# A change to a kernel

A Trainium2 kernel in raw Bass. Each change is traced through the code before it is run; then its result is given, and at the end why.

## The inputs

The reference program's inputs, by name, type and shape:

~~~text
x: float32 [4, 256, 256]
ctx_512: float32 [4, 256, 64]
g_xattn: float32 [2]
g_ffn: float32 [2]
L0_xattn_Wq: float32 [64, 64]
L0_xattn_Wk: float32 [64, 64]
L0_xattn_gamma_raw: float32 []
L0_ffn_gate_w: float32 [64, 256]
L0_ffn_w13: float32 [64, 256, 256]
L0_ffn_w2: float32 [64, 256, 128]
L1_xattn_Wq: float32 [256, 256]
L1_xattn_Wkv_expand: float32 [512, 64]
L1_xattn_Wout: float32 [256, 256]
L1_ffn_gate_w: float32 [8, 256]
L1_ffn_w_gate: float32 [8, 128, 256]
L1_ffn_w_up: float32 [8, 128, 256]
L1_ffn_w_down: float32 [8, 256, 128]
L1_ffn_sh_gate: float32 [256, 256]
L1_ffn_sh_up: float32 [256, 256]
L1_ffn_sh_down: float32 [256, 256]
L1_ffn_se_gate_w: float32 [1, 256]
~~~

## The kernel

This version passes the check below. Parts that the changes do not touch are left out, as marked.

~~~python
from contextlib import ExitStack
import concourse.bass as bass
from concourse import mybir
F32 = mybir.dt.float32
BF16 = mybir.dt.bfloat16
I32 = mybir.dt.int32
F32R = mybir.dt.float32r
ACT = mybir.ActivationFunctionType
ALU = mybir.AluOpType
AX = mybir.AxisListType
ds = bass.ds
P = 128
B, N, D = 4, 256, 256
DC = 64
T = B * N
TT = T // P
BT = N // P
KC = D // P
E0, TOP0 = 64, 8
I0 = 128
CAP = 192
CLASSES = ((0, 192), (11, 160), (35, 128))
SP_ = CAP // 2
SLOTS = E0 * CAP
SLOTS_OUT = sum([size for first, size in CLASSES if e >= first][-1] for e in range(E0))
SKIP = 65536.0
RING = 8
ORING = 4
KTH = int(N * 0.3)
ROUNDS = (KTH + 7) // 8
NH, HD = 16, 16
HP = 32
HG, GH = NH * HP // P, P // HP
HS = 64
UNITS = NH * HS // P
E1 = 8
NF = E1 + 2
EPS = 1e-5
RSQRT_GUESS = float(0x5F3759DF)
NEWTON = 3
NORM_STEPS = 2 * BT + 2 + 3 * NEWTON
LOWEST = -3.0e38
POW_AT = 2
SIM_SCALE = 1.0 / 16.0
HEAD_SCALE = HD ** -0.5
class Steps:
    def __init__(self, eng, sem):
        self.eng, self.sem, self.n = eng, sem, 0
    def done(self, ins):
        self.n += 1
        ins.then_inc(self.sem, 1)
    def wait(self, behind=0):
        self.eng.wait_ge(self.sem, self.n - behind)
    def end(self):
        self.wait()
        self.eng.sem_clear(self.sem)
        self.n = 0
def gated_block(nc, xs, ys, x, ctxT, raw, wqk0, gate0, wexp, wq1, wk1, wv1, wo1, gate1, wgu1, wd1, spread, cf, cb, out):
    with ExitStack() as ctx:
        def sb(name, shape, dt=F32):
            return ctx.enter_context(nc.sbuf_tensor(name, shape, dt))
        def sem(name):
            return ctx.enter_context(nc.semaphore(name))
        X = sb("X", [P, TT, D])
        CT = sb("CT", [DC, T])
        WQK0 = sb("WQK0", [DC, 2, P])
        GATE0 = sb("GATE0", [P, KC, E0])
        WQ1 = sb("WQ1", [P, KC, KC, P])
        WK1 = sb("WK1", [DC, KC, P])
        WV1 = sb("WV1", [DC, D])
        WO1 = sb("WO1", [P, KC, D])
        GATE1 = sb("GATE1", [P, KC, E1 + 1])
        with ExitStack() as early:
            WGU1 = early.enter_context(nc.sbuf_tensor("WGU1", [P, NF, KC, 2, P], F32))
        PP = sb("PP", [P, 2 * GH, N + P])
        XH = sb("XH", [P, KC, N], F32R)
        XL = sb("XL", [P, KC, N], F32R)
        XB3 = sb("XB3", [P, KC * N])
        PAST = sb("PAST", [P, NF * KC * 2 * P - 2 * GH * (N + P) - 3 * KC * N])
        WD1 = sb("WD1", [P, NF, D])
        SPREADB = sb("SPREADB", [P, 4, UNITS // KC, P], BF16)
        CF = sb("CF", [P, P + NH + BT * E0 + E0 + 1])
        ident, sel_head = CF[:, 0:P], CF[:, P:P + NH]
        slot_base = CF[:, P + NH:P + NH + BT * E0].rearrange("p (t e) -> p t e", t=BT)
        expert_row, expert_col = CF[:, P + NH + BT * E0:P + NH + BT * E0 + E0], CF[:, P + NH + BT * E0 + E0:]
        CB = sb("CB", [P, 6, P], BF16)
        numbersb = CB[:, 5, :]
        identb, mask_qk, mask_kq, before, onesb = (CB[:, i, :] for i in range(5))
        RAW = sb("RAW", [P, 5])
        SC = sb("SC", [P, 8])
        X1 = sb("X1", [P, TT, D])
        MOE = sb("MOE", [P, TT, D])
        K8 = sb("K8", [P, TT, TOP0])
        IDX = sb("IDX", [P, TT, TOP0], I32)
        IDXG = sb("IDXG", [P, TT, TOP0], I32)
        W8 = sb("W8", [P, TT, TOP0])
        with ExitStack() as early:
            def sb_early(name, shape, dt=F32):
                return early.enter_context(nc.sbuf_tensor(name, shape, dt))
            XNT = sb_early("XNT", [P, KC, T])
            XNA = sb_early("XNA", [P, TT, D])
            C0 = sb_early("C0", [P, TT, E0])
            KEY = sb_early("KEY", [P, TT, E0])
            C0M = sb_early("C0M", [P, TT, E0])
            C0X = sb_early("C0X", [P, TT, E0])
            WR = sb_early("WR", [P, RING, 3 * D])
            XE = sb_early("XE", [P, RING, 2, D])
            XTE = sb_early("XTE", [P, 2, KC, CAP])
            SGE = sb_early("SGE", [P, 2, CAP])
            HE = sb_early("HE", [P, 2, CAP])
            OE = sb_early("OE", [P, ORING, 2, D])
            KEY2 = sb_early("KEY2", [P, TT, E0])
            CKR = sb_early("CKR", [P, E0])
            CKC = sb_early("CKC", [P, 2])
            ROW = sb_early("ROW", [P, 3, E0])
            OH = sb_early("OH", [P, E0], BF16)
            DG = sb_early("DG", [P, E0], BF16)
            ORD = sb_early("ORD", [P, E0], I32)
        KP = sb("KP", [P, 2, KC, N], F32R)
        QP = sb("QP", [P, 2, KC, N], F32R)
        SPREAD = sb("SPREAD", [P, 4, UNITS // KC, P], F32R)
        SEL = sb("SEL", [P, NH, P], F32R)
        KS = sb("KS", [P, UNITS, N], F32R)
        QS = sb("QS", [P, UNITS, 2, N], F32R)
        WGH = sb("WGH", [P, NF, KC, 2, P], F32R)
        WGL = sb("WGL", [P, NF, KC, 2, P], F32R)
        QK = sb("QK", [P, 2, N])
        SIM = sb("SIM", [P, BT, N])
        TH = sb("TH", [P, BT, N])
        WORK = sb("WORK", [P, BT, N])
        TOP = sb("TOP", [P, BT, 8])
        AM = sb("AM", [P, BT, N])
        BASE = sb("BASE", [P, BT, N])
        XW = sb("XW", [P, BT, D])
        XN = sb("XN", [P, BT, D])
        ST = sb("ST", [P, BT, 6])
        MV = sb("MV", [P, BT, 2])
        RS = sb("RS", [P, BT, 8])
        STX = sb("STX", [P, TT, 6])
        MVX = sb("MVX", [P, TT, 2])
        RSX = sb("RSX", [P, TT, 8])
        XB = sb("XB", [P, KC, N])
        MINUS_HALF = sb("MINUS_HALF", [P, TT])
        LR = sb("LR", [P, BT, E0])
        MB = sb("MB", [P, TT, E0], BF16)
        FM = sb("FM", [P, 3])
        FLAG = sb("FLAG", [P, 1], I32)
        EQ = sb("EQ", [P, TOP0, E0])
        L8 = sb("L8", [P, BT, 8])
        SM = sb("SM", [P, TT, 4])
        GB = sb("GB", [P, BT, TOP0, D])
        WE = WR
        ZERO = GB[:, 0, :, :].rearrange("p j d -> p (j d)")
        SG = GB[:, 0, 0:4, :].rearrange("p (q k) n -> p q (k n)", q=2)
        HH = GB[:, 0, 4:8, :].rearrange("p (q k) n -> p q (k n)", q=2)
        ODD = GB[:, 1, 0:6, :].rearrange("p (s k) n -> p s (k n)", s=3).rearrange("p s (t n) -> p s t n", t=BT)
        SIMS, THS, BASES = ((first[:, :, :], ODD[:, i, :, :]) for i, first in enumerate((SIM, TH, BASE)))
        CTB = sb("CTB", [DC, N])
        X2, X3, FA, OUT, SG1, H1, XR = BASE, SIM, TH, WORK, AM, XW, QK
        XN3 = EQ.rearrange("p j e -> p (j e)").rearrange("p (t d) -> p t d", t=BT)
        XF = X[:, :, :].rearrange("p t d -> p (t d)")
        OS = XF[:, 0:HG * N].rearrange("p (g n) -> p g n", g=HG)
        ONT = XF[:, HG * N:HG * N + BT * D].rearrange("p (t d) -> p t d", t=BT)
        ON = XF[:, HG * N + BT * D:].rearrange("p (k n) -> p k n", k=KC)
        VA = sb("VA", [P, BT, NH, HP])
        NM = sb("NM", [P, BT, NH])
        NMP = sb("NMP", [P, BT, 2, NH], F32R)
        MT = sb("MT", [P, N + P], F32R)
        RD = sb("RD", [P, BT, NH])
        G14 = sb("G14", [P, BT, 16])
        G14R = sb("G14R", [P, BT, 16])
        TP = sb("TP", [P, BT, 8])
        T8 = sb("T8", [P, BT, 8])
        EG = sb("EG", [P, BT, 16])
        ZP = sb("ZP", [P, 1])
        CM = sb("CM", [P, BT, E1 + 1])
        GS = sb("GS", [P, BT, 8])
        PS = ctx.enter_context(nc.psum_tensor("PS", [P, 8, 512], F32))
        def bank(i, **dims):
            shape = PS[:, i, :]
            return shape
        psQK = PS[:, 0, :].rearrange("p (a n) -> p a n", a=2)
        psS = PS[:, 1, :].rearrange("p (a n) -> p a n", a=2)
        psT = PS[:, 2, :].rearrange("p (a n) -> p a n", a=2)
        psX = PS[:, 3, :].rearrange("p (a n) -> p a n", a=2)
        psL = PS[:, 4, 0:BT * E0].rearrange("p (a n) -> p a n", a=BT)
        psR = PS[:, 5, 0:BT * E0].rearrange("p (a n) -> p a n", a=BT)
        psN = PS[:, 6, 0:E0]
        psC = PS[0:E0, 7, 0:1]
        psOrder, psPlace = PS[:, 7, E0:2 * E0], PS[:, 7, 2 * E0:3 * E0]
        psXE = [PS[:, i, 0:KC * CAP].rearrange("p (k n) -> p k n", k=KC) for i in range(2)]
        psGE = [PS[:, 2 + i, 0:2 * CAP].rearrange("p (a n) -> p a n", a=2) for i in range(2)]
        psOE = [PS[:, 4 + i, :].rearrange("p (r n) -> p r n", r=2) for i in range(2)]
        psKc = PS[:, 3, :].rearrange("p (a n) -> p a n", a=2)
        psQc = PS[:, 4, :].rearrange("p (a n) -> p a n", a=2)
        psK = PS[:, 0:4, :].rearrange("p b (g n) -> p (b g) n", g=2)
        psQ = psK
        ps1 = PS[:, 0:4, :].rearrange("p (s h) c -> p s h c", s=2)
        psM = PS[0:2 * NH, 0, 0:N]
        ps2 = PS[:, 0:3, :]
        psO = PS[:, 3:5, :].rearrange("p b (g n) -> p (b g) n", g=2)
        psOT = PS[:, 0:2, :].rearrange("p t (h c) -> p t h c", h=NH)
        psNT = PS[:, 2, :].rearrange("p (a n) -> p a n", a=2)
        psY = psV = psX2 = psX3 = PS[:, 4, :].rearrange("p (a n) -> p a n", a=2)
        psG = PS[:, 4, 0:BT * (E1 + 1)].rearrange("p (a n) -> p a n", a=BT)
        psGU = PS[:, 5:7, :].rearrange("p s (a n) -> p s a n", a=2)
        psW = PS[:, 7, :].rearrange("p (a n) -> p a n", a=2)
        names = """loaded_ctx loaded_x loaded_raw loaded_gate0 loaded_l1 tanh_done scalars_done
            projected qk_copied scores_done sim_copied th_ready masked summed xn_ready xn_flipped
            xnt_copied logits_done max_ready exp_done dve_scalar dve_mix act_mix x1_kept
            stats_ready rs_ready coef_ready base_ready var_ready rsx_ready half_set eps_added
            gu_done silu_done h_done o_done o_used
            zero_set zeroed mask_ready ranked idx_ready scattered counted order_set order_done order_ready flag_ready w8_ready
            all_stored general_done gb_used xt_flipped xt_copied gue_done silue_done he_done oe_done oe_copied dve_w8
            e_ctx e_spread e_wh e_wl e_zeros e_xh e_xl e_va e_xr e_x3 e_xn e_flip e_xt e_k e_v e_q e_hi_k e_hi_q e_lo_k e_lo_q e_k_spread e_q_spread e_ks e_qs e_s1 e_max e_nm e_flipmax e_mt
            e_set e_s2 e_exp e_av e_os e_ot e_ont e_nt e_on e_y e_xn3 e_flip3 e_xt3 e_gate e_gmax e_gexp
            e_gu e_silu e_h e_down e_acc e_out dve_l1 pool_set stored""".split()
        S = {n: sem(n) for n in names}
        w_loaded = [sem(f"w_loaded{i}") for i in range(2)]
        wr_loaded = [sem(f"wr_loaded{i}") for i in range(RING)]
        xe_loaded = [sem(f"xe_loaded{i}") for i in range(RING)]
        oe_stored = [sem(f"oe_stored{i}") for i in range(ORING)]
        gathered = [[sem(f"gathered{i}_{j}") for j in range(TOP0)] for i in range(BT)]
        def cap(place):
            return [size for first, size in CLASSES if place >= first][-1]
        def out_row(place):
            return sum(cap(e) for e in range(place))
        def parts_of(place):
            parts = 1 if cap(place) <= P else 2
            return parts, cap(place) // parts
        def expert_steps(eng, step):
            for e in range(13):
                step(0, e)
            with eng.Fori(0, 2) as turn:
                for u in range(RING):
                    step(turn, 13 + u)
            for e in range(29, 37):
                step(0, e)
            with eng.Fori(0, 3) as turn:
                for u in range(RING):
                    step(turn, 37 + u)
            for e in range(61, E0):
                step(0, e)
        def uses(turn, place, ring):
            return turn * (RING // ring) + place // ring
        def reused(turn, place, ring):
            return place >= ring or not isinstance(turn, int)
        block = ctx.enter_context(nc.Block())
        @block.sync
        def _(sp):
            sp.dma_start(RAW[:, :], raw.to_broadcast([P, 5])).then_inc(S["loaded_raw"], 16)
            sp.dma_start(CT[:, :], ctxT).then_inc(S["loaded_ctx"], 16)
            sp.dma_start(WQK0[:, :, :], wqk0).then_inc(S["loaded_ctx"], 16)
            sp.dma_start(X[:, :, :], x.rearrange("(t p) d -> p t d", p=P)).then_inc(S["loaded_x"], 16)
            sp.dma_start(CF[:, :], cf).then_inc(S["loaded_gate0"], 16)
            sp.dma_start(GATE0[:, :, :], gate0).then_inc(S["loaded_gate0"], 16)
            sp.dma_start(CB[:, :, :], cb).then_inc(S["loaded_gate0"], 16)
            sp.wait_ge(S["zero_set"], 1)
            for i in range(SLOTS // (8 * P)):
                sp.dma_start(xs[i * 8 * P:(i + 1) * 8 * P, :].rearrange("(p r) d -> p (r d)", p=P), ZERO)\
                  .then_inc(S["zeroed"], 16)
            for dst, src in ((WQ1[:, :, :, :], wq1), (WK1[:, :, :], wk1), (WV1[:, :], wv1), (WO1[:, :, :], wo1),
                             (GATE1[:, :, :], gate1), (SPREADB[:, :, :, :], spread), (WGU1[:, :, :, :, :], wgu1), (WD1[:, :, :], wd1)):
                sp.dma_start(dst, src).then_inc(S["loaded_l1"], 16)
            sp.wait_ge(S["order_ready"], 1)
            def expert(e):
                return sp.value_load(ORD[0:1, e:e + 1], min_val=0, max_val=E0 - 1)
            def load_weights(e, n):
                sp.dma_start(WR[:, e % RING, :], wexp[ds(n * P, P), :]).then_inc(wr_loaded[e % RING], 16)
            def load_slots(e, n):
                parts, rows = parts_of(e)
                sp.dma_start(XE[0:rows, e % RING, 0:parts, :], xs[ds(n * CAP, cap(e)), :].rearrange("(p r) d -> p r d", r=parts))\
                  .then_inc(xe_loaded[e % RING], 16)
            first = [expert(e) for e in range(RING)]
            for e in range(RING):
                load_weights(e, first[e])
            sp.wait_ge(S["scattered"], 16 * TT * TOP0)
            for e in range(RING):
                load_slots(e, first[e])
            for e in range(RING, E0):
                n = expert(e)
                sp.wait_ge(S["oe_done"], e - RING + 1)
                load_slots(e, n)
                load_weights(e, n)
            for i in range(ORING):
                sp.wait_ge(oe_stored[i], 16 * len(range(i, E0, ORING)))
            sp.sem_inc(S["all_stored"], 1)
            sp.wait_ge(S["flag_ready"], 1)
            with sp.If(sp.value_load(FLAG[0:1, 0:1])):
                sp.wait_ge(S["he_done"], E0)
                for s in range(2):
                    sp.dma_start(WE[:, s, :], wexp[s * P:(s + 1) * P, :]).then_inc(w_loaded[s], 16)
                with sp.Fori(1, E0 // 2) as i:
                    for s in range(2):
                        sp.wait_ge(S["o_done"], (i * 2 + s - 1) * TT)
                        sp.dma_start(WE[:, s, :], wexp[ds(i * (2 * P) + s * P, P), :]).then_inc(w_loaded[s], 16)
            with sp.Fori(0, B) as b:
                sp.wait_ge(S["e_out"], b + 1)
                sp.dma_start(out[ds(b * N, N), :].rearrange("(t p) d -> p t d", p=P), OUT[:, :, :]).then_inc(S["stored"], 16)
            sp.wait_ge(S["stored"], 16 * B)
        @block.gpsimd
        def _(pool):
            nc.gpsimd.memset(ZERO, 0.0).then_inc(S["zero_set"], 1)
            nc.gpsimd.memset(MINUS_HALF[:, :], -0.5).then_inc(S["half_set"], 1)
            pool.wait_ge(S["half_set"], 1)
            pool.wait_ge(S["stats_ready"], 1)
            nc.gpsimd.tensor_scalar(RSX[:, :, 3:4], MVX[:, :, 1:2], EPS, None, ALU.add).then_inc(S["eps_added"], 1)
            pool.wait_ge(S["eps_added"], 1)
            nc.gpsimd.tensor_tensor(RSX[:, :, 0:1], RSX[:, :, 3:4], MINUS_HALF[:, :].unsqueeze(2), ALU.pow).then_inc(S["rsx_ready"], 1)
            nc.gpsimd.memset(VA[:, :, :, :], 0.0).then_inc(S["pool_set"], 1)
            pool.wait_ge(S["pool_set"], 1)
            nc.gpsimd.memset(VA[:, :, :, HD:HD + 1], 1.0).then_inc(S["pool_set"], 1)
            nc.gpsimd.memset(MOE[:, :, :], 0.0).then_inc(S["pool_set"], 1)
            nc.gpsimd.memset(G14[:, :, :], 1.0e30).then_inc(S["pool_set"], 1)
            nc.gpsimd.memset(TP[:, :, :], 1.0e30).then_inc(S["pool_set"], 1)
            def norm_scale(b):
                pool.wait_ge(S["var_ready"], b + 1)
                nc.gpsimd.tensor_scalar(RS[:, :, 3:4], MV[:, :, 1:2], EPS, None, ALU.add).then_inc(S["eps_added"], 1)
                pool.wait_ge(S["eps_added"], b + 2)
                nc.gpsimd.tensor_tensor(RS[:, :, 0:1], RS[:, :, 3:4], MINUS_HALF[:, 0:BT].unsqueeze(2), ALU.pow).then_inc(S["rs_ready"], 1)
            norm_scale(0)
            pool.wait_ge(S["zeroed"], 16 * (SLOTS // (8 * P)))
            for t in range(TT):
                pool.wait_ge(S["xn_ready"], t // BT + 1)
                pool.wait_ge(S["idx_ready"], t // BT + 1)
                for j in range(TOP0):
                    if t % BT == BT - 1 and j == POW_AT and t // BT + 1 < B:
                        norm_scale(t // BT + 1)
                    pool.indirect_dma_start(out=xs, out_offset=bass.IndirectOffsetOnAxis(ap=IDX[:, t, j:j + 1], axis=0),
                                            in_=XNA[:, t, :], in_offset=None, bounds_check=SLOTS - 1, oob_is_err=False)\
                        .then_inc(S["scattered"], 16)
            pool.wait_ge(S["pool_set"], 5)
            nc.gpsimd.tensor_copy(CTB[:, :], CT[:, 0:N]).then_inc(S["e_ctx"], 1)
            pool.wait_ge(S["all_stored"], 1)
            pool.wait_ge(S["general_done"], 1)
            def gather(t):
                for j in range(TOP0):
                    pool.indirect_dma_start(out=GB[:, t % BT, j, :], out_offset=None, in_=ys,
                                            in_offset=bass.IndirectOffsetOnAxis(ap=IDXG[:, t, j:j + 1], axis=0),
                                            bounds_check=SLOTS_OUT - 1, oob_is_err=False).then_inc(gathered[t % BT][j], 16)
            for b in range(B):
                for i in range(BT):
                    if b:
                        pool.wait_ge(S["gb_used"], b * BT + i - BT + 1)
                    gather(b * BT + i)
                if b:
                    pool.wait_ge(S["e_v"], b)
                    nc.gpsimd.tensor_copy(CTB[:, :], CT[:, b * N:(b + 1) * N]).then_inc(S["e_ctx"], 1)
        @block.tensor
        def _(pe):
            mm = nc.tensor.matmul
            pe.wait_ge(S["loaded_ctx"], 32)
            def scores(b):
                pe.wait_ge(S["qk_copied"], b)
                for a in range(2):
                    last = mm(psQK[:, a, :], WQK0[:, a, :], CT[:, b * N:(b + 1) * N], start=True, stop=True)
                last.then_inc(S["projected"], 1)
                pe.wait_ge(S["qk_copied"], b + 1)
                pe.wait_ge(S["sim_copied"], b)
                for t in range(BT):
                    last = mm(psS[:, t, :], QK[:, 0, t * P:(t + 1) * P], QK[:, 1, :], start=True, stop=True)
                last.then_inc(S["scores_done"], 1)
            def mix(b):
                pe.wait_ge(S["base_ready"], b + 1)
                pe.wait_ge(S["x1_kept"], b)
                for t in range(BT):
                    mm(psT[:, t, :], ident, BASES[b % 2][:, t, :], start=True, stop=False)
                    if t == 0:
                        pe.wait_ge(S["masked"], b + 1)
                    mm(psT[:, t, :], ident, AM[:, t, :], start=False, stop=False)
                    for c in range(BT):
                        last = mm(psT[:, t, c * P:(c + 1) * P], AM[:, c, t * P:(t + 1) * P], ident, start=False, stop=(c == BT - 1))
                last.then_inc(S["summed"], 1)
            def logits(b):
                pe.wait_ge(S["xn_ready"], b + 1)
                pe.wait_ge(S["xnt_copied"], b)
                for k in range(KC):
                    for t in range(BT):
                        last = nc.tensor.transpose(psX[:, k, t * P:(t + 1) * P], XNA[:, b * BT + t, k * P:(k + 1) * P], ident)
                last.then_inc(S["xn_flipped"], 1)
                pe.wait_ge(S["xnt_copied"], b + 1)
                pe.wait_ge(S["mask_ready"], b)
                pe.wait_ge(S["exp_done"], b)
                for t in range(BT):
                    for k in range(KC):
                        last = mm(psL[:, t, :], XNT[:, k, (b * BT + t) * P:(b * BT + t + 1) * P], GATE0[:, k, :], start=(k == 0), stop=(k == KC - 1))
                last.then_inc(S["logits_done"], 1)
            def ranks(b):
                pe.wait_ge(S["mask_ready"], b + 1)
                pe.wait_ge(S["idx_ready"], b)
                for t in range(BT):
                    n = b * BT + t
                    for m in range(n):
                        mm(psR[:, t, :], onesb, MB[:, m, :], start=(m == 0), stop=False)
                    last = mm(psR[:, t, :], before, MB[:, n, :], start=(n == 0), stop=True)
                last.then_inc(S["ranked"], 1)
            scores(0)
            scores(1)
            pe.wait_ge(S["loaded_gate0"], 48)
            for b in range(B):
                mix(b)
                logits(b)
                ranks(b)
                if b + 2 < B:
                    scores(b + 2)
            for n in range(TT):
                last = mm(psN, onesb, MB[:, n, :], start=(n == 0), stop=(n == TT - 1))
            for n in range(TT):
                last = mm(psC, MB[:, n, :], onesb[:, 0:1], start=(n == 0), stop=(n == TT - 1))
            last.then_inc(S["counted"], 1)
            pe.wait_ge(S["order_set"], 1)
            mm(psOrder, numbersb[0:E0, :], OH[0:E0, :], start=True, stop=True)
            mm(psPlace, onesb[0:E0, :], DG[0:E0, :], start=True, stop=True).then_inc(S["order_done"], 1)
            def flip(turn, place):
                e = turn * RING + place
                parts, rows = parts_of(place)
                pe.wait_ge(xe_loaded[place % RING], uses(turn, place, RING) * 16 + 16)
                if reused(turn, place, 2):
                    pe.wait_ge(S["xt_copied"], e - 1)
                for k in range(KC):
                    for r in range(parts):
                        last = nc.tensor.transpose(psXE[place % 2][:, k, r * rows:(r + 1) * rows],
                                                   XE[0:rows, place % RING, r, k * P:(k + 1) * P], ident[0:rows, 0:rows])
                last.then_inc(S["xt_flipped"], 1)
            def gate_up(turn, place):
                e = turn * RING + place
                pe.wait_ge(S["xt_copied"], e + 1)
                pe.wait_ge(wr_loaded[place % RING], uses(turn, place, RING) * 16 + 16)
                if reused(turn, place, 2):
                    pe.wait_ge(S["he_done"], e - 1)
                W13 = WR[:, place % RING, 0:2 * D].rearrange("p (k a c) -> p k a c", k=KC, a=2)
                for a in range(2):
                    for k in range(KC):
                        last = mm(psGE[place % 2][:, a, 0:cap(place)], W13[:, k, a, :], XTE[:, place % 2, k, 0:cap(place)], start=(k == 0), stop=(k == KC - 1))
                last.then_inc(S["gue_done"], 1)
            def down_slots(turn, place):
                e = turn * RING + place
                pe.wait_ge(S["he_done"], e + 1)
                if reused(turn, place, 2):
                    pe.wait_ge(S["oe_copied"], e - 1)
                parts, rows = parts_of(place)
                for r in range(parts):
                    last = mm(psOE[place % 2][0:rows, r, :], HE[:, place % 2, r * rows:(r + 1) * rows], WR[:, place % RING, 2 * D:3 * D],
                              start=True, stop=True)
                last.then_inc(S["oe_done"], 1)
            def step(turn, place):
                if place + 1 < E0:
                    flip(turn, place + 1)
                gate_up(turn, place)
                if place:
                    down_slots(turn, place - 1)
            flip(0, 0)
            expert_steps(pe, step)
            down_slots(0, E0 - 1)
            def all_tokens():
                with pe.Fori(0, E0 // 2) as i:
                    for s in range(2):
                        pe.wait_ge(w_loaded[s], (i + 1) * 16)
                        W13 = WE[:, s, 0:2 * D].rearrange("p (k a c) -> p k a c", k=KC, a=2)
                        W2 = WE[:, s, 2 * D:3 * D]
                        for q in range(2):
                            pe.wait_ge(S["h_done"], (i * 2 + s) * 2 + q)
                            for a in range(2):
                                for k in range(KC):
                                    last = mm(PS[:, a, :], W13[:, k, a, :], XNT[:, k, q * 512:(q + 1) * 512],
                                              start=(k == 0), stop=(k == KC - 1))
                            last.then_inc(S["gu_done"], 1)
                            pe.wait_ge(S["h_done"], (i * 2 + s) * 2 + q + 1)
                            for t in range(4):
                                n = q * 4 + t
                                if n < 4:
                                    pe.wait_ge(S["o_used"], (i * 2 + s) * TT + (n + 1) - 1)
                                else:
                                    pe.wait_ge(S["o_used"], (i * 2 + s) * TT + n - 3)
                                mm(PS[:, 4 + t, 0:D], HH[:, q, t * P:(t + 1) * P], W2,
                                   start=True, stop=True).then_inc(S["o_done"], 1)
            pe.wait_ge(S["flag_ready"], 1)
            with pe.If(pe.value_load(FLAG[0:1, 0:1])):
                all_tokens()
            pe.wait_ge(S["loaded_l1"], 16 * 8)
            pe.wait_ge(S["oe_copied"], E0)
            pe.wait_ge(S["pool_set"], 5)
            pe.wait_ge(S["general_done"], 1)
            def spread(dst, part, which):
                for g in range(UNITS):
                    for i in range(2):
                        last = mm(dst[:, g, :], SPREAD[:, which + i, g % (UNITS // KC), :], part[:, i, g // (UNITS // KC), :],
                                  start=(i == 0), stop=(i == 1))
                return last
            def keys(b):
                pe.wait_ge(S["e_ctx"], b + 1)
                for m in range(KC):
                    last = mm(psKc[:, m, :], WK1[:, m, :], CTB[:, :], start=True, stop=True)
                last.then_inc(S["e_k"], 1)
            def spread_keys(b):
                pe.wait_ge(S["e_spread"], 1)
                pe.wait_ge(S["e_lo_k"], b + 1)
                spread(psK, KP, 0).then_inc(S["e_k_spread"], 1)
            def values(b):
                for t in range(BT):
                    last = mm(psV[:, t, :], CTB[:, t * P:(t + 1) * P], WV1[:, :], start=True, stop=True)
                last.then_inc(S["e_v"], 1)
            def down(f, c):
                pe.wait_ge(S["e_h"], f * NF + c + 1)
                pe.wait_ge(S["e_acc"], f * NF + c)
                for t in range(BT):
                    last = mm(psW[:, t, :], H1[:, c % 2, t * P:(t + 1) * P], WD1[:, c, :], start=True, stop=True)
                last.then_inc(S["e_down"], 1)
# ... lines 509 to 523 left out
                def fill(c):
                    if f is not None:
                        chunk(f, c)
# ... lines 527 to 565 left out
                def average(g):
                    pe.wait_ge(S["e_exp"], b * NH + (g + 1) * GH)
                    for c in range(BT):
                        for j in range(GH):
                            last = mm(psO[j * HP:(j + 1) * HP, g, c * P:N], VA[:, c, g * GH + j, :],
                                      PP[:, g % 2 * GH + j, c * N:N + c * P], start=(c == 0), stop=(c == BT - 1))
                    last.then_inc(S["e_av"], 1)
# ... lines 573 to 632 left out
        def _(act):
            A = nc.scalar
# ... lines 635 to 637 left out
            def scores(b):
                act.wait_ge(S["projected"], b + 1)
                A.copy(QK[:, :, :], psQK).then_inc(S["qk_copied"], 1)
                act.wait_ge(S["scores_done"], b + 1)
                if b >= 2:
                    act.wait_ge(S["masked"], b - 1)
                A.mul(SIMS[b % 2], psS, SIM_SCALE).then_inc(S["sim_copied"], 1)
                act.wait_ge(S["sim_copied"], b + 1)
                A.activation(THS[b % 2], SIMS[b % 2], ACT.Tanh, scale=0.5).then_inc(S["act_mix"], 1)
                act.wait_ge(S["act_mix"], b + 1)
                act.wait_ge(S["scalars_done"], 1)
                A.activation(THS[b % 2], THS[b % 2], ACT.Identity, scale=SC[:, 5:6], bias=SC[:, 5:6]).then_inc(S["th_ready"], 1)
            def base(b):
                act.wait_ge(S["coef_ready"], 1)
                if b >= 2:
                    act.wait_ge(S["summed"], b - 1)
                for t in range(BT):
                    n = b * BT + t
                    last = A.activation(BASES[b % 2][:, t, :], X[:, n, :], ACT.Identity, scale=RSX[:, n, 1:2], bias=RSX[:, n, 2:3])
                last.then_inc(S["base_ready"], 1)
# ... lines 658 to 675 left out
            def copy_flipped(turn, place):
                e = turn * RING + place
                act.wait_ge(S["xt_flipped"], e + 1)
                if reused(turn, place, 2):
                    act.wait_ge(S["gue_done"], e - 1)
                A.copy(XTE[:, place % 2, :, 0:cap(place)], psXE[place % 2][:, :, 0:cap(place)]).then_inc(S["xt_copied"], 1)
            def step(turn, place):
                e = turn * RING + place
                if place + 1 < E0:
                    copy_flipped(turn, place + 1)
                act.wait_ge(S["gue_done"], e + 1)
                if reused(turn, place, 2):
                    act.wait_ge(S["he_done"], e - 1)
                A.activation(SGE[:, place % 2, 0:cap(place)], psGE[place % 2][:, 0, 0:cap(place)], ACT.Silu).then_inc(S["silue_done"], 1)
                if place >= 2:
                    store_slots(turn, place - 2)
            def store_slots(turn, place):
                e = turn * RING + place
                act.wait_ge(S["oe_copied"], e + 1)
                parts, rows = parts_of(place)
                act.dma_start(ys[ds(out_row(place) + turn * (RING * cap(place)), cap(place)), :].rearrange("(p r) d -> p r d", r=parts), OE[0:rows, place % ORING, 0:parts, :])\
                   .then_inc(oe_stored[place % ORING], 16)
# ... lines 698 to 701 left out
            def all_tokens():
                with act.Fori(0, E0) as e:
                    for q in range(2):
                        act.wait_ge(S["gu_done"], e * 2 + q + 1)
                        if q == 0:
                            act.wait_ge(S["h_done"], e * 2)
                        A.activation(SG[:, q, :], PS[:, 0, :], ACT.Silu).then_inc(S["silu_done"], 1)
# ... lines 709 to 715 left out
            def keys_values(b):
                act.wait_ge(S["e_k"], b + 1)
                A.copy(KP[:, 0, :, :], psKc).then_inc(S["e_hi_k"], 1)
                act.wait_ge(S["e_v"], b + 1)
                A.copy(VA[:, :, :, 0:HD], psV.rearrange("p t (h c) -> p t h c", h=NH)).then_inc(S["e_va"], 1)
            def spread_keys(b):
                act.wait_ge(S["e_k_spread"], b + 1)
                A.copy(KS[:, :, :], psK).then_inc(S["e_ks"], 1)
            def chunk(f, c):
                act.wait_ge(S["e_gu"], f * NF + c + 1)
                if c >= 2:
                    act.wait_ge(S["e_h"], f * NF + c - 1)
                A.activation(SG1[:, c % 2, :], psGU[:, c % 2, 0, :], ACT.Silu).then_inc(S["e_silu"], 1)
            def turn(b, f, ahead):
                def fill(c):
                    if f is not None:
                        chunk(f, c)
# ... lines 733 to 790 left out
        def _(dve):
            V = nc.vector
# ... lines 793 to 823 left out
            def norm(st, src, dst):
                norm_stats(st, lambda t: src[:, t, :], ST, MV, RS)
                for t in range(BT):
                    last = V.tensor_scalar(dst[:, t, :], src[:, t, :], MV[:, t, 0:1], RS[:, t, 0:1], ALU.subtract, ALU.mult)
                return last
            st = Steps(dve, S["dve_mix"])
            def top_rounds(b, first, last):
                for r in range(first, last):
                    src = SIMS[b % 2] if r == 0 else WORK
                    for t in range(BT):
                        if r:
                            st.wait(1)
                        st.done(V.max(TOP[:, t, :], src[:, t, :]))
                    if r < ROUNDS - 1:
                        for t in range(BT):
                            st.wait(1)
                            st.done(V.match_replace(WORK[:, t, :], TOP[:, t, :], src[:, t, :], LOWEST))
            def coefficients():
                dve.wait_ge(S["loaded_x"], 16)
                for t in range(TT):
                    st.done(V.bn_stats(STX[:, t, :], X[:, t, :]))
                st.wait()
                for t in range(TT):
                    last = V.bn_aggr(MVX[:, t, :], STX[:, t, :])
                    if t < TT - 1:
                        st.done(last)
                last.then_inc(S["stats_ready"], 1)
            def base_scale():
                dve.wait_ge(S["stats_ready"], 1)
                dve.wait_ge(S["rsx_ready"], 1)
                st.done(V.tensor_scalar(RSX[:, :, 1:2], RSX[:, :, 0:1], c_norm, None, ALU.mult))
                st.wait()
                st.done(V.scalar_tensor_tensor(RSX[:, :, 2:3], MVX[:, :, 0:1], -1.0, RSX[:, :, 1:2], ALU.mult, ALU.mult))
                st.wait()
                V.tensor_scalar(RSX[:, :, 1:2], RSX[:, :, 1:2], 1.0, None, ALU.add).then_inc(S["coef_ready"], 1)
            def mask(b):
                k = (KTH - 1) % 8
                dve.wait_ge(S["th_ready"], b + 1)
                dve.wait_ge(S["summed"], b)
                st.wait()
                for t in range(BT):
                    last = V.scalar_tensor_tensor(AM[:, t, :], SIMS[b % 2][:, t, :], TOP[:, t, k:k + 1], THS[b % 2][:, t, :], ALU.is_ge, ALU.mult)
                    if t < BT - 1:
                        st.done(last)
                last.then_inc(S["masked"], 1)
                dve.wait_ge(S["masked"], b + 1)
            def mix_stats(b):
                dve.wait_ge(S["x1_kept"], b + 1)
                for t in range(BT):
                    st.done(V.bn_stats(ST[:, t, :], X1[:, b * BT + t, :]))
                st.wait()
                for t in range(BT):
                    last = V.bn_aggr(MV[:, t, :], ST[:, t, :])
                    if t < BT - 1:
                        st.done(last)
                last.then_inc(S["var_ready"], 1)
            def mix_norm(b):
                dve.wait_ge(S["var_ready"], b + 1)
                dve.wait_ge(S["rs_ready"], b + 1)
                for t in range(BT):
                    last = V.tensor_scalar(XNA[:, b * BT + t, :], X1[:, b * BT + t, :], MV[:, t, 0:1], RS[:, t, 0:1], ALU.subtract, ALU.mult)
                    if t < BT - 1:
                        st.done(last)
                last.then_inc(S["xn_ready"], 1)
            def choose(b):
                dve.wait_ge(S["logits_done"], b + 1)
                for t in range(BT):
                    st.done(V.max(L8[:, t, :], psL[:, t, :]))
                st.wait()
                st.done(V.tensor_scalar(SM[:, b * BT:(b + 1) * BT, 0:1], L8[:, :, 0:1], -1.0, None, ALU.mult))
                for t in range(BT):
                    st.done(V.match_replace(LR[:, t, :], L8[:, t, :], psL[:, t, :], LOWEST))
                st.wait()
                V.tensor_tensor(MB[:, b * BT:(b + 1) * BT, :], psL, LR[:, :, :], ALU.not_equal).then_inc(S["mask_ready"], 1)
            def place(b):
                keys = KEY[:, b * BT:(b + 1) * BT, :]
                dve.wait_ge(S["mask_ready"], b + 1)
                dve.wait_ge(S["ranked"], b + 1)
                st.done(V.tensor_tensor(keys, psR, slot_base, ALU.add))
                st.wait()
                st.done(V.tensor_tensor(keys, keys, MB[:, b * BT:(b + 1) * BT, :], ALU.mult))
                st.wait()
                for t in range(BT):
                    st.done(V.max(K8[:, b * BT + t, :], keys[:, t, :]))
                st.wait()
                V.tensor_scalar(IDX[:, b * BT:(b + 1) * BT, :], K8[:, b * BT:(b + 1) * BT, :], -1.0, None, ALU.add).then_inc(S["idx_ready"], 1)
# ... lines 910 to 949 left out
            V.tensor_copy(ORD[:, :], psOrder).then_inc(S["order_ready"], 1)
            (_, most), (at1, size1), (at2, size2) = CLASSES
            st.done(V.tensor_scalar(ROW[:, 0, :], psPlace, float(at1), float(most - size1), ALU.is_ge, ALU.mult))
            st.done(V.tensor_scalar(ROW[:, 1, :], psPlace, float(at2), float(size1 - size2), ALU.is_ge, ALU.mult))
# ... lines 954 to 995 left out
            def copy_out(turn, place):
                e = turn * RING + place
                dve.wait_ge(S["oe_done"], e + 1)
                if reused(turn, place, ORING):
                    dve.wait_ge(oe_stored[place % ORING], uses(turn, place, ORING) * 16)
                parts, rows = parts_of(place)
                V.tensor_copy(OE[0:rows, place % ORING, 0:parts, :], psOE[place % 2][0:rows, 0:parts, :]).then_inc(S["oe_copied"], 1)
            def step(turn, place):
                e = turn * RING + place
                dve.wait_ge(S["silue_done"], e + 1)
                if reused(turn, place, 2):
                    dve.wait_ge(S["oe_done"], e - 1)
                V.tensor_tensor(HE[:, place % 2, 0:cap(place)], SGE[:, place % 2, 0:cap(place)], psGE[place % 2][:, 1, 0:cap(place)], ALU.mult).then_inc(S["he_done"], 1)
                if place:
                    copy_out(turn, place - 1)
# ... lines 1011 to 1037 left out
            def low_weights(first):
                part = slice(first, first + NF // 2)
                dve.wait_ge(S["e_wh"], 1)
                V.tensor_tensor(WGL[:, part, :, :, :].rearrange("p c k a n -> p (c k a n)"), WGU1[:, part, :, :, :].rearrange("p c k a n -> p (c k a n)"),
                                WGH[:, part, :, :, :].rearrange("p c k a n -> p (c k a n)").bitcast(F32), ALU.subtract).then_inc(S["e_wl"], 1)
            def combine(st, b, t):
                for j in range(TOP0):
                    dve.wait_ge(gathered[t][j], (b + 1) * 16)
                    if j:
                        st.wait()
                    so_far = X2[:, t, :] if j else MOE[:, ds(b * BT + t, 1), :]
                    ins = V.scalar_tensor_tensor(X2[:, t, :], GB[:, t, j, :], W8[:, ds(b * BT + t, 1), j:j + 1], so_far, ALU.mult, ALU.add)
                    if j < TOP0 - 1:
                        st.done(ins)
                    else:
                        ins.then_inc(S["gb_used"], 1)
            def enter(st, b):
                dve.wait_ge(S["gb_used"], b * BT + BT)
                st.done(V.scalar_tensor_tensor(X2[:, :, :], X2[:, :, :], c_ffn0, X1[:, ds(b * BT, BT), :], ALU.mult, ALU.add))
                st.wait()
                norm(st, X2, XN).then_inc(S["e_xn"], 1)
            def split_keys(b):
                dve.wait_ge(S["e_hi_k"], b + 1)
                V.tensor_tensor(KP[:, 1, :, :], psKc, KP[:, 0, :, :].bitcast(F32), ALU.subtract).then_inc(S["e_lo_k"], 1)
            def add_up(f, c):
                dve.wait_ge(S["e_down"], f * NF + c + 1)
                dve.wait_ge(S["e_acc"], f * NF + c)
                for t in range(BT):
                    w = CM[:, t, min(c, E1):min(c, E1) + 1]
                    if c == 0:
                        last = V.tensor_scalar(FA[:, t, :], psW[:, t, :], w, None, ALU.mult)
                    else:
                        last = V.scalar_tensor_tensor(FA[:, t, :], psW[:, t, :], w, FA[:, t, :], ALU.mult, ALU.add)
                last.then_inc(S["e_acc"], 1)
            def chunk(f, c):
                dve.wait_ge(S["e_silu"], f * NF + c + 1)
                if c >= 2:
                    dve.wait_ge(S["e_down"], f * NF + c - 1)
                V.tensor_tensor(H1[:, c % 2, :], SG1[:, c % 2, :], psGU[:, c % 2, 1, :], ALU.mult).then_inc(S["e_h"], 1)
                if c:
                    add_up(f, c - 1)
            def leave(f):
                add_up(f, NF - 1)
                dve.wait_ge(S["e_acc"], (f + 1) * NF)
                dve.wait_ge(S["stored"], f * 16)
                V.scalar_tensor_tensor(OUT[:, :, :], FA[:, :, :], c_ffn1, X3[:, :, :], ALU.mult, ALU.add).then_inc(S["e_out"], 1)
            def gates(st, b):
                dve.wait_ge(S["e_gate"], b + 1)
                st.done(V.tensor_copy(G14[:, :, 0:E1], psG[:, :, 0:E1]))
                st.done(V.tensor_copy(GS[:, :, 2:3], psG[:, :, E1:E1 + 1]))
                st.wait()
                for t in range(BT):
                    st.done(V.max(T8[:, t, :], G14[:, t, 0:E1]))
                st.wait()
                st.done(V.tensor_copy(TP[:, :, 0:2], T8[:, :, 0:2]))
                st.done(V.tensor_scalar(GS[:, :, 0:1], T8[:, :, 0:1], -1.0, None, ALU.mult))
                st.wait()
                V.tensor_scalar(GS[:, :, 1:2], T8[:, :, 0:1], 1.0, None, ALU.mult).then_inc(S["e_gmax"], 1)
# ... lines 1096 to 1111 left out
                def fill(c):
                    if f is not None:
                        chunk(f, c)
# ... lines 1115 to 1187 left out
def kernel(**inputs):
# ... lines 1189 to 1192 left out
    def at(name):
        return np.asarray(inputs[name])
    def chunks(w):
        return w.reshape(-1, P, w.shape[-1]).transpose(1, 0, 2)
# ... lines 1197 to 1210 left out
    cf[:, P + NH:P + NH + BT * E0] = np.tile(np.arange(E0) * CAP + 1, BT)
# ... lines 1212 to 1247 left out
    for name, a in ins.items():
        a = np.ascontiguousarray(a)
        arrays[f"in_{name}"] = a
        args.append(nc.dram_tensor(f"in_{name}", a.shape, mybir.dt.from_np(a.dtype), kind="ExternalInput").ap())
    args.append(nc.dram_tensor("out_0", (T, D), F32, kind="ExternalOutput").ap())
    xs = nc.dram_tensor("slots_in", (SLOTS, D), F32, kind="Internal").ap()
    ys = nc.dram_tensor("slots_out", (SLOTS_OUT, D), F32, kind="Internal").ap()
# ... lines 1255 to 1258 left out
~~~

## The check

Each version is built for the chip and then run in the instruction-level simulator with its race detector on. The run must end, and the outputs must be finite and agree with the reference within bounds. A version can fail by a data race, a semaphore race, a deadlock, NaN or inf, wrong values, a read of memory that it has not written, or a refusal by the build. The simulator fills memory that was never written with NaN and refuses most reads of bytes that still belong to an earlier tile.

## Change 1, to the kernel above

~~~diff
--- before.py
+++ after.py
@@ -19,7 +19,7 @@
 E0, TOP0 = 64, 8
 I0 = 128
 CAP = 192
-CLASSES = ((0, 192), (11, 160), (35, 128))
+CLASSES = ((0, 192), (11, 160), (35, 112))
 SP_ = CAP // 2
 SLOTS = E0 * CAP
 SLOTS_OUT = sum([size for first, size in CLASSES if e >= first][-1] for e in range(E0))
@@ -302,7 +302,8 @@
         def _(pool):
             nc.gpsimd.memset(ZERO, 0.0).then_inc(S["zero_set"], 1)
             nc.gpsimd.memset(MINUS_HALF[:, :], -0.5).then_inc(S["half_set"], 1)
-            pool.wait_ge(S["half_set"], 1)
+            nc.gpsimd.memset(GB[:, 1, 6:, :], 0.0).then_inc(S["half_set"], 1)
+            pool.wait_ge(S["half_set"], 2)
             pool.wait_ge(S["stats_ready"], 1)
             nc.gpsimd.tensor_scalar(RSX[:, :, 3:4], MVX[:, :, 1:2], EPS, None, ALU.add).then_inc(S["eps_added"], 1)
             pool.wait_ge(S["eps_added"], 1)
~~~

### Trace

1. Hunks in order.
   - `CLASSES` third entry 128 → 112. It feeds `SLOTS_OUT`, `cap`, `out_row`, `parts_of`, the shapes at places 35 to 63, and `size2` on the vector engine.
   - Pool gains `memset(GB[:, 1, 6:, :], 0.0)`, incrementing `half_set`.
   - The wait on `half_set` goes from 1 to 2.

2. Output rows. Before: 11·192 + 24·160 + 29·128 = 2112 + 3840 + 3712 = 9664. After: 2112 + 3840 + 3248 = 9200. `ys` and the gather's `bounds_check` both use `SLOTS_OUT`. `out_row(63)` = 2112 + 3840 + 28·112 = 9088, and 9088 + 112 = 9200, exactly the end.

3. Do the rolled loops mix classes? The first `Fori` covers places 13..28, all 160. Places 29..36 are unrolled, so the border at 35 is static. The second `Fori` covers 37..60, all 112. At turn 2, u = 0 the expert is e = 53: `out_row(37)` = 5952 + 224 = 6176, plus 2·8·112 = 1792, gives 7968. Directly, `out_row(53)` = 5952 + 18·112 = 7968. They agree.

4. Shapes at place 35. `parts_of` gives (1, 112). The load fills `XE[0:112, 3, 0:1, :]`; the flip reads those 112 rows with `ident[0:112, 0:112]`. The psXE, XTE, psGE, SGE and HE accesses end at column 112. `down_slots` writes `psOE[1][0:112, 0, :]`, and `copy_out` and `store_slots` take the same 112 rows. A 112-row fp32 output is within one bank, and nothing reads rows 112..127 at these places. The ring counts do not depend on size.

5. Index mapping. `ROW[:, 1, :]` now carries 160 − 112 = 48 for places ≥ 35, and `ROW[:, 0, :]` carries 32. So 192 − 32 − 48 = 112 matches `cap`. The rest of the mapping and the flag lie in left-out lines 954 to 995; the printed ones derive from `CLASSES`. `slot_base` and `xs` use `CAP` = 192, untouched.

6. Can an expert overflow 112? The mean count is 1024·8/64 = 128, and place 35 lies just past the middle of the order if places run by descending count. More than 112 tokens there is quite likely, so `FLAG` may now be set and the general path may run. This needs a closer look at both that path and skipped gathers.

7. General path ordering. SP first waits for every `oe_stored`, so all WR reads and psOE copies are over before `WE` (= WR) is loaded. PE waits `w_loaded`, which carries that order to banks 4 and 5. At i = 1, s = 0 SP waits `o_done` ≥ 8, expert 0's eight outputs. For q = 1 PE waits `h_done` ≥ 2e + 1 before rewriting banks 0 and 1. At n = 4 it waits `o_used` ≥ 8e + 1, freeing bank 4; at n = 0 it waits 8e. The printed part is consistent. `all_tokens` is left out on the vector side.

8. Skipped gathers: `oob_is_err=False` leaves the destination as it was, and `combine` then reads it. Is every GB byte written beforehand? `ZERO` covers `GB[:, 0]`. `ODD` is three slabs of 2·256 floats, hence `GB[:, 1, 0:6]`; batch 1 writes SIMS, THS and BASES over all of it. Left over is `GB[:, 1, 6:8]`, exactly the new memset. First contents are therefore finite, and a zero weight gives zero. Whether `W8` is zeroed for skipped pairs is in unprinted lines; `C0X`, `SKIP` and `w8_ready` are only names here.

9. New memset races? Its bytes are disjoint from `ODD`, `SG`, `HH` and `ZERO`. The only later writers are Pool's own gathers, after the wait for 2. Their `gathered` increments reach the vector engine before `combine` reads. The memset has a legal SBUF operand; GpSimd may write SBUF.

10. Semaphore: both `half_set` increments come from Pool and the wait wants their total, 2, so it cannot be met early. Neither depends on another engine, so no cycle arises. `MINUS_HALF` remains ordered before both `pow` operations.

11. ODD and HH bytes read after a skip: `combine` follows `general_done` through Pool's gathers, and mixing was closed by `summed`. No unordered read shows.

12. Weighing. The printed lines hold for the smaller class, and the memset closes the only GB bytes without a writer. The riskiest new access is `combine` reading `GB[:, 1, 6:8]` after a skipped gather, closed by the memset and `half_set` ≥ 2. What remains is the unprinted overflow handling, where a mistake would give wrong values. The forecast is a pass.

Verdict before the run: it passes the check (chance of passing: 72 in 100).

### Result

The version passed the check.

## Why change 1 passed

A near version produced NaN or inf:

~~~text
NonfiniteError: GB has 32768 nan elements, 100%
~~~

From that version to this one:

~~~diff
--- before.py
+++ after.py
@@ -303,5 +303,6 @@
             nc.gpsimd.memset(ZERO, 0.0).then_inc(S["zero_set"], 1)
             nc.gpsimd.memset(MINUS_HALF[:, :], -0.5).then_inc(S["half_set"], 1)
-            pool.wait_ge(S["half_set"], 1)
+            nc.gpsimd.memset(GB[:, 1, 6:, :], 0.0).then_inc(S["half_set"], 1)
+            pool.wait_ge(S["half_set"], 2)
             pool.wait_ge(S["stats_ready"], 1)
             nc.gpsimd.tensor_scalar(RSX[:, :, 3:4], MVX[:, :, 1:2], EPS, None, ALU.add).then_inc(S["eps_added"], 1)
~~~

The weak place is a gather that writes nothing. `gather` uses `oob_is_err=False`, so an index beyond `SLOTS_OUT - 1` leaves its `GB[:, t % BT, j, :]` untouched, and `combine` still multiplies that slice by `W8`. A zero weight does not help, because NaN times zero is NaN.

Earlier writers cover most of `GB`. `ZERO` is all of `GB[:, 0]`, and `ODD` is `GB[:, 1, 0:6]`: 3 slabs of 2·256 floats are 6·256. Only `GB[:, 1, 6:8]` has no writer before the gathers. The added `nc.gpsimd.memset(GB[:, 1, 6:, :], 0.0)` fills it, and `wait_ge(S["half_set"], 2)` puts it ahead of Pool's later work.

The near version lacks that memset and waits for 1. Its message counts 32768 elements, which is 128·256: one whole `[P, D]` slice of `GB`, all NaN. It does not name the instruction or the index. Likely the slice is j = 6 of t = 1, unwritten when the gather or `combine` meets it. A whole slice suggests that the overflow path skips every row, but the lines that set `IDXG` and `W8` are left out. The rule comes from the code and the message.

On a chip. No chip run of this version is shown, and a pass in the simulator leaves that open.

The trace in hindsight. The forecast was right. Step 8 decided it: it found `GB[:, 1, 6:8]` as the only bytes without an earlier writer and matched them to the memset.

The recount agrees: 9200 output rows, 7968 for place 53, and 8 for the first `o_done` wait. Steps 5, 7 and 8 rested partly on left-out lines (index mapping, the rest of `all_tokens`, and `W8`), and step 6's overflow was a likelihood. The pass settles those doubts for the simulator on the tested inputs. The near message supports that a slice is met unwritten, though it does not print `FLAG`.

To carry over. When a smaller capacity can make bounds-checked gathers skip rows, list every byte of their destination and find a finite write that comes before the first read, since a zero weight does not remove NaN.
